# A change to a kernel

A Trainium2 kernel in raw Bass for eight cores. Each change is traced through the code before it is run; then its result is given, and at the end why.

## The inputs

From the reference program:

~~~python
kernel_name = 'mk_xattn_seq_d2_seqx_r2_369d7a'
~~~

The reference program's inputs, by name, type and shape, before any split over the cores:

~~~text
x: float32 [32, 256, 512]
ctx_512: float32 [32, 256, 256]
fside_BxSxS_0: float32 [32, 256, 256]
L0_xattn_a_ln1_g: float32 [512]
L0_xattn_a_ln1_b: float32 [512]
L0_xattn_a_ln2_g: float32 [256]
L0_xattn_a_ln2_b: float32 [256]
L0_xattn_a_Wq: float32 [512, 512]
L0_xattn_a_bq: float32 [512]
L0_xattn_a_Wk: float32 [256, 512]
L0_xattn_a_bk: float32 [512]
L0_xattn_a_Wv: float32 [256, 512]
L0_xattn_a_bv: float32 [512]
L0_xattn_a_Wo: float32 [512, 512]
L0_xattn_a_bo: float32 [512]
L0_xattn_v_ln1_g: float32 [512]
L0_xattn_v_ln1_b: float32 [512]
L0_xattn_v_ln2_g: float32 [256]
L0_xattn_v_ln2_b: float32 [256]
L0_xattn_v_Wq: float32 [512, 512]
L0_xattn_v_bq: float32 [512]
L0_xattn_v_Wk: float32 [256, 512]
L0_xattn_v_bk: float32 [512]
L0_xattn_v_Wv: float32 [256, 512]
L0_xattn_v_bv: float32 [512]
L0_xattn_v_Wo: float32 [512, 512]
L0_xattn_v_bo: float32 [512]
L0_xattn_ln_g: float32 [512]
L0_xattn_ln_b: float32 [512]
L0_xattn_fc_W: float32 [512, 512]
L0_xattn_fc_b: float32 [512]
L1_xattn_Wq: float32 [512, 512]
L1_xattn_bq: float32 [512]
L1_xattn_Wk: float32 [256, 512]
L1_xattn_bk: float32 [512]
L1_xattn_Wv: float32 [256, 512]
L1_xattn_bv: float32 [512]
L1_xattn_Wo: float32 [512, 512]
L1_xattn_bo: float32 [512]
~~~

## The kernel

This version passes the check below. Parts that the changes do not touch are left out, as marked.

~~~python
from contextlib import ExitStack
import concourse.bass as bass
from concourse import mybir
F32 = mybir.dt.float32
F32R = mybir.dt.float32r
ALU = mybir.AluOpType
ACT = mybir.ActivationFunctionType
AX = mybir.AxisListType
P = 128
EPS = 1e-5
HI, LO = 0, 1
N_CORES = 8
VECTORS = [(f"{k}_{name}", width) for k in ("a", "v")
           for name, width in (("g1", 512), ("b1", 512), ("g2", 256), ("b2", 256), ("bq", 512), ("bk", 512), ("bv", 512))]
VECTORS += [("1_bq", 512), ("1_bk", 512), ("1_bv", 512), ("ln_g", 512), ("ln_b", 512)]
ROWS = (("attn", 0, 2), ("fc", 32, 1), ("1", 64, 1))
KEY_WIDTH = 256 + 1
QK_WIDTH, QK_STRIDE, VO_WIDTH = 512 + 256, 512 + 256 + 8, 256 + 512
def build_kernel(nc, x, ctx, ctxT, fside, vectors, key_rows, rows, weights, fc_W, out):
    B, L, D = x.shape
    K, C = ctx.shape[1:]
    E = weights["a"]["qk"].shape[1] * P
    NT, NK, ND, NC, NE = L // P, K // P, D // P, C // P, E // P
    SCALE = float(E) ** -0.5
    ATT = ("a", "v", "1")
# ... lines 26 to 31 left out
    with ExitStack() as stack:
        def sb(name, shape, dt=F32, on=stack):
            return on.enter_context(nc.sbuf_tensor("t_" + name, shape, dt))
        def sem(name):
            return stack.enter_context(nc.semaphore(name))
        M = {k: sb(f"M_{k}", [P, 2, ND, C], F32R) for k in ATT}
# ... lines 38 to 46 left out
        banks = [stack.enter_context(nc.psum_tensor(f"bank{j}", [P, 512], F32)) for j in range(8)]
# ... lines 48 to 57 left out
        NS = 3 * 2
# ... lines 59 to 84 left out
        def pair(name, k):
            return sb(f"{name}_{k}", [P, 2, 2, 256], F32R)
# ... lines 87 to 97 left out
        cT |= {k: pair("cT", k) for k in "av"}
        A0, A1, A2, F0, F1, F2, N0, N1 = banks
        names = """
            x_loaded ctx_loaded fside_loaded ctx1_loaded ctxT1_loaded out0_stored out1_stored
# ... lines 102 to 118 left out
        names += """
            columns_loaded key_row_loaded bias_rows_loaded fc_loaded ident_ready ones_ready
            key_row_spread key_scale_ready key_bias_ready bk_ready G_done G_taken H_done M_high M_split O_high O_split
            m_raw_step m_step m_done m_shift_ready m_copied qk_step drift_ready level_ready
            u_step u_done u_copied row_scaled row_step row_done row_copied fc_high fc_split fc_row_step
        """.split()
        s = {n: sem(n) for n in names}
        def column(name, j=None):
            at, width = vector_at[name]
            return cols[:, at:at + width] if j is None else cols[:, at + j:at + j + 1]
        PIECES = {("qk", "a"): [(0, 1), (1, 2), (2, 3), (3, 4)]}
        def pieces(w, k):
            return PIECES.get((w, k), [(0, 2), (2, 4)])
        def loaded(engine, w, k, chunks=range(NE)):
            slot, uses = {"a": (0, 1), "v": (1, 1), "1": (0, 2)}[k]
            for j, (first, end) in enumerate(pieces(w, k)):
                if first <= chunks[-1] and chunks[0] < end:
                    engine.wait_ge(s[f"{w}_slot{slot}_{j}_loaded"], 16 * uses)
        def WqT(n, e):
            return raw_qk[n % 2][:, e, 0:D]
        def WkT(n, e, width=C):
            return raw_qk[n % 2][:, e, D:D + width]
        def WvT(n, e):
            return raw_vo[n % 2][:, e, 0:C]
        def Wo(n, e):
            return raw_vo[n % 2][:, e, C:VO_WIDTH]
        G_bank, H_bank = [[A0, A1, A2, F0], [A0, A1, A2, F0], [F0, F1]], [[F1, F2], [F1, F2], [F2, F0]]
        u_bank, small_bank, small_at = N0, [A1, A1, F1], [0, 4, 0]
        row_bank, fc_row_bank = {"v": N0, "1": F0}, N1
        def G_of(n, j):
            return G_bank[n][j][:, 0:C] if n < 2 else G_bank[n][j // 2][:, (j % 2) * C:(j % 2 + 1) * C]
        x_rows = x.rearrange("b (t p) d -> b p t d", p=P)
        ctx_rows = ctx.rearrange("b (t p) d -> b p t d", p=P)
        ctxT_rows = ctxT.rearrange("b (t p) d -> b p t d", p=P)
        fside_rows = fside.rearrange("b (t p) d -> b p t d", p=P)
        out_rows = out.rearrange("b (t p) d -> b p t d", p=P)
        SUM_STEPS = ND
        ROW_ADDS = [[(0, 0, 3), (1, 1, 4), (2, 2, 5), (3, 3, 6)], [(0, 4, 9), (1, 5, 10), (2, 6, 11), (3, 7, 12)],
                    [(1, 8, 14), (2, 9, 15), (3, 10, 16)]]
        ROW_STEP_OF = {number: step for adds in ROW_ADDS for _, number, step in adds}
        ROW_KEYS = [(1, 2), (7, 8)]
        ROW_DONE = {"v": 13, "1": 17}
        def row_slot(number):
            return [row_term[:, 0, :], row_term[:, 1, :], rows_of(ctx1_in), rows_of(ctxT1_in)][number % 4]
        ITERATIONS = [(0, "NTAW"), (1, "NTAF"), (2, "NTAFZ"), (3, "AFZ")]
        LAST = B - 1
        assert B == len(ITERATIONS)
        WARM_UP = 9
        def row_tile(t):
            return t * P, P
        def in_tile(tile, half, span):
            return tile[:, half, :, span[0]:span[0] + span[1]]
        def in_bank(bank, span, chunks=2):
            return bank[:, 0:chunks * span[1]].rearrange("p (c l) -> p c l", c=chunks)
        def layer_rows(f):
            return x_in if f == LAST else y
        def layer_keys(f):
            return (kT["v"], rows_split["a"], cT["a"]) if f == LAST else (kT["1"], rows_split["1"], cT["1"])
        def halves(tile, part, half):
            return tile[:, part, 2 * half:2 * half + 2, :].rearrange("p c l -> p (c l)")
        def flat(tile, part):
            return tile[:, part, :, :].rearrange("p c l -> p (c l)")
        def rows_of(tile):
            return tile[:, :, :].rearrange("p c l -> p (c l)")
        def fold_v_was_read(engine):
            engine.wait_ge(s["H_done"], 2)
            engine.wait_ge(s["m_raw_step"], 2 * NE)
            engine.wait_ge(s["row_scaled"], 2 * NE)
            engine.wait_ge(s["m_done"], 2)
            engine.wait_ge(s["G_taken"], 2)
            engine.wait_ge(s["qk_step"], 3)
            engine.wait_ge(s["M_split"], 2)
        def fold_1_was_read(engine):
            engine.wait_ge(s["H_done"], 3)
            engine.wait_ge(s["u_done"], 1)
            engine.wait_ge(s["m_done"], 3)
            engine.wait_ge(s["row_done"], 3)
            engine.wait_ge(s["fc_split"], 1)
# ... lines 197 to 199 left out
            def load_weights(w, n, k, which):
                target = (raw_qk[n % 2][:, :, 0:QK_WIDTH], raw_vo[n % 2][:, :, :])[w == "vo"]
                for j, (first, end) in enumerate(pieces(w, k)):
                    if j in which:
                        sp.dma_start(target[:, first:end, :],
                                     weights[k][w][:, first:end, :]).then_inc(s[f"{w}_slot{n % 2}_{j}_loaded"], 16)
            def load_batch(n):
                sp.wait_ge(s["a_hat_ready"], n)
                sp.dma_start(ctx_in[:, :, :], ctx_rows[n]).then_inc(s["ctx_loaded"], 16)
                sp.wait_ge(s["v_hat_ready"], n)
                sp.dma_start(fside_in[:, :, :], fside_rows[n]).then_inc(s["fside_loaded"], 16)
                if n > 0:
                    sp.wait_ge(s["x_bias_ready"], n)
                    sp.wait_ge(s["x_hat_ready"], n)
                sp.dma_start(x_in[:, :, :], x_rows[n]).then_inc(s["x_loaded"], 16)
            def load_context(f):
                if f == 0:
                    sp.wait_ge(s["row_step"], ROW_STEP_OF[10])
                else:
                    sp.wait_ge(s["rows_1_split"], f)
                sp.dma_start(ctx1_in[:, :, :], ctx_rows[f]).then_inc(s["ctx1_loaded"], 16)
                if f > 0:
                    sp.wait_ge(s["kT_1_split"], f)
                sp.dma_start(ctxT1_in[:, :, :], ctxT_rows[f]).then_inc(s["ctxT1_loaded"], 16)
            def store(z):
                for t in range(NT):
                    sp.wait_ge(s[f"z{t}_ready"], z + 1)
                    sp.dma_start(out_rows[z, :, t], layer_rows(z)[:, t, :]).then_inc(s[f"out{t}_stored"], 16)
# ... lines 228 to 258 left out
        def _(pe):
            PASSES = ((HI, HI), (HI, LO), (LO, HI))
            HIGH_LEFT, LOW_LEFT = PASSES[:2], PASSES[2:]
            HIGH_RIGHT, LOW_RIGHT = PASSES[::2], PASSES[1:2]
            def product3(out, left, right, chunks, passes=PASSES):
                last = passes[-1] if passes in (PASSES, LOW_LEFT, LOW_RIGHT) else None
                for c in range(chunks):
                    for h, g in passes:
                        mm = pe.matmul(out, left(h, c), right(g, c), start=c == 0 and (h, g) == (HI, HI),
                                       stop=c == chunks - 1 and (h, g) == last)
                return mm
            def project(bank, k, source, passes=PASSES, parts=range(NC)):
                for j in parts:
                    at = (j - parts[0]) * L
                    mm = product3(bank[:, at:at + L], lambda h, c: M[k][:, h, c, j * P:(j + 1) * P],
                                  lambda g, c: source[:, g, c, :], ND, passes)
                return mm
            def scores(bank, k, keys, tiles=range(NT), first=0, passes=PASSES):
                for t in tiles:
                    at = first + (t - tiles[0]) * K
                    mm = product3(bank[:, at:at + K], lambda h, c: qT[k][:, h, c, t * P:(t + 1) * P],
                                  lambda g, c: keys[:, g, c, :], NC, passes)
                return mm
            def turn(bank, blocks):
                for j, b in enumerate(blocks):
                    mm = pe.transpose(bank[:, j * P:(j + 1) * P], b, ident[:, :])
                return mm
            def turned_probs(k, tiles=range(NT)):
                return [probs[k][:, t, c * P:(c + 1) * P] for c in range(NK) for t in tiles]
            def mix(bank, k, key_rows, passes=PASSES, parts=range(NC), first=0):
                for j in parts:
                    at = first + (j - parts[0]) * L
                    mm = product3(bank[:, at:at + L], lambda h, c: key_rows[:, h, c, j * P:(j + 1) * P],
                                  lambda g, c: pT[k][:, g, c, :], NK, passes)
                return mm
            def turned_half(tile, half):
                return [tile[:, t, c * P:(c + 1) * P] for c in (2 * half, 2 * half + 1) for t in range(NT)]
            def turned_rows(tile, t):
                return [tile[:, t, c * P:(c + 1) * P] for c in range(ND)]
            def turned_keys(tile):
                return [tile[:, t, c * P:(c + 1) * P] for c in range(NC) for t in range(NK)]
            def attention_out(bank, t):
                for k in "av":
                    for c in range(NC):
                        for h, g in ((HI, HI), (HI, LO), (LO, HI)):
                            mm = pe.matmul(bank[:, :], cT[k][:, h, c, t * P:(t + 1) * P], Wvo[k][:, g, c, :],
                                           start=k == "a" and c == 0 and (h, g) == (HI, HI),
                                           stop=k == "v" and c == NC - 1 and (h, g) == (LO, HI))
                return mm
            def product_rows(bank, tile, t, weight, chunks, passes=PASSES):
                return product3(bank[:, :], lambda h, c: tile[:, h, c, t * P:(t + 1) * P],
                                lambda g, c: weight[:, g, c, :], chunks, passes)
            def turn_x(n):
                pe.wait_ge(s["ident_ready"], 2)
                pe.wait_ge(s["x_hat_ready"], n + 1)
                turn(N0, turned_half(x_hat, 0)).then_inc(s["xT0_done"], 1)
                turn(N1, turned_half(x_hat, 1)).then_inc(s["xT1_done"], 1)
            def turn_keys(n):
                pe.wait_ge(s["a_hat_ready"], n + 1)
                pe.wait_ge(s["xT0_split"], n + 1)
                turn(N0, turned_keys(a_hat)).then_inc(s["kT_a_done"], 1)
                pe.wait_ge(s["v_hat_ready"], n + 1)
                pe.wait_ge(s["xT1_split"], n + 1)
                turn(N1, turned_keys(v_hat)).then_inc(s["kT_v_done"], 1)
            def fold(out, left, right, chunks=range(NE)):
                for e in chunks:
                    mm = pe.matmul(out, left(e), right(e), start=e == 0, stop=e == NE - 1)
                return mm
            def fold_M(n, k):
                pe.wait_ge(s["bk_ready"], n + 1)
                for first, end in pieces("qk", k):
                    loaded(pe, "qk", k, range(first, end))
                    for j in range(ND):
                        mm = fold(G_bank[n][j][:, 0:KEY_WIDTH], lambda e: WqT(n, e)[:, j * P:(j + 1) * P],
                                  lambda e: WkT(n, e, KEY_WIDTH), range(first, end))
                mm.then_inc(s["G_done"], 1)
            def fold_M_half(n, k, half):
                loaded(pe, "qk", k)
                for j in (2 * half, 2 * half + 1):
                    mm = fold(G_of(n, j), lambda e: WqT(n, e)[:, j * P:(j + 1) * P], lambda e: WkT(n, e))
                mm.then_inc(s["G_done"], 1)
            def fold_O(n, k, j, chunks=range(NE)):
                loaded(pe, "vo", k, chunks)
                mm = fold(H_bank[n][j][:, :], lambda e: WvT(n, e)[:, j * P:(j + 1) * P], lambda e: Wo(n, e), chunks)
                if j == NC - 1 and chunks[-1] == NE - 1:
                    mm.then_inc(s["H_done"], 1)
            def spread_key_row():
                pe.wait_ge(s["key_row_loaded"], 16)
                for j, row_banks in enumerate(((F1, N0), (F2, N1))):
                    for row, bank in enumerate(row_banks):
                        pe.matmul(bank[:, 0:KEY_WIDTH], ones[0:1, :], key_row[0:1, j, row, :],
                                  start=True, stop=True).then_inc(s["key_row_spread"], 1)
            def fold_u():
                pe.wait_ge(s["u_step"], NE)
                pe.matmul(u_bank[:, :], ones[:, :], u_part[:, :], start=True, stop=True).then_inc(s["u_done"], 1)
            def fold_m(n, k):
                if n < 2:
                    pe.wait_ge(s["m_step"], (n + 1) * SUM_STEPS)
                    pe.wait_ge(s["qk_step"], 2 * n + 2)
                    part, last = m_part[k], qk[k][:, :]
                else:
                    pe.wait_ge(s["m_raw_step"], 3 * NE)
                    part, last = m_raw, m_raw[:, C:KEY_WIDTH]
                small, at = small_bank[n], small_at[n]
                pe.matmul(small[:, at + NC:at + NC + 1], ones[:, :], last, start=True, stop=True)
                for j in range(NC):
                    mm = pe.matmul(small[:, at + j:at + j + 1], part[:, j * P:(j + 1) * P], ones[:, 0:1],
                                   start=True, stop=True)
                mm.then_inc(s["m_done"], 1)
            def fold_row(k):
                pe.wait_ge(s["row_step"], ROW_DONE[k])
                pe.matmul(row_bank[k][:, :], ones[:, :], row_part[:, :], start=True, stop=True).then_inc(s["row_done"], 1)
            pe.wait_ge(s["ones_ready"], 1)
            for _ in range(WARM_UP):
                pe.matmul(A2[:, 0:P], ones[:, :], ones[:, :], start=True, stop=True)
            spread_key_row()
            fold_M(0, "a")
            pe.wait_ge(s["key_scale_ready"], 2)
            fold_O(0, "a", 0, (0, 1))
            fold_O(0, "a", 1, (0, 1))
            fold_O(0, "a", 0, (2, 3))
            fold_O(0, "a", 1, (2, 3))
            pe.wait_ge(s["G_taken"], 1)
            fold_M(1, "v")
            pe.wait_ge(s["key_bias_ready"], 2)
            turn_x(0)
            pe.wait_ge(s["O_split"], 1)
            pe.wait_ge(s["row_step"], ROW_KEYS[0][-1])
            fold_O(1, "v", 0)
            fold_O(1, "v", 1)
            pe.wait_ge(s["G_taken"], 2)
            fold_m(0, "a")
            fold_m(1, "v")
            pe.wait_ge(s["M_split"], 1)
            pe.wait_ge(s["xT0_split"], 1)
            pe.wait_ge(s["xT1_split"], 1)
            project(A0, "a", xT).then_inc(s["q_a_done"], 1)
            turn_keys(0)
            pe.wait_ge(s["M_split"], 2)
            pe.wait_ge(s["m_copied"], 2)
            project(A1, "v", xT).then_inc(s["q_v_done"], 1)
            pe.wait_ge(s["q_a_split"], 1)
            pe.wait_ge(s["kT_a_split"], 1)
            scores(A2, "a", kT["a"]).then_inc(s["s_a_done"], 1)
            fold_M_half(2, "1", 0)
            fold_row("v")
            pe.wait_ge(s["q_v_split"], 1)
            pe.wait_ge(s["kT_v_split"], 1)
            scores(A0, "v", kT["v"]).then_inc(s["s_v_done"], 1)
            pe.wait_ge(s["O_split"], 2)
            pe.wait_ge(s["row_step"], ROW_KEYS[1][-1])
            fold_M_half(2, "1", 1)
            pe.wait_ge(s["fc_row_step"], ND + 1)
            pe.matmul(fc_row_bank[:, :], ones[:, :], fc_part[:, :], start=True, stop=True).then_inc(s["row_done"], 1)
            pe.wait_ge(s["probs_a"], 1)
            turn(A1, turned_probs("a")).then_inc(s["pT_a_done"], 1)
            fold_O(2, "1", 0)
            pe.wait_ge(s["probs_v"], 1)
            turn(A2, turned_probs("v")).then_inc(s["pT_v_done"], 1)
            pe.wait_ge(s["row_copied"], 1)
            fold_u()
            pe.wait_ge(s["rows_a_split"], 1)
            pe.wait_ge(s["pT_a_split"], 1)
            mix(A0, "a", rows_split["a"]).then_inc(s["c_a_done"], 1)
            pe.wait_ge(s["M_high"], 2 * ND + 1)
            pe.wait_ge(s["M_split"], 3)
            fold_O(2, "1", 1, (0, 1))
            pe.wait_ge(s["rows_v_split"], 1)
            pe.wait_ge(s["pT_v_split"], 1)
            mix(A1, "v", rows_split["v"]).then_inc(s["c_v_done"], 1)
            fold_O(2, "1", 1, (2, 3))
            pe.wait_ge(s["c_a_split"], 1)
            pe.wait_ge(s["c_v_split"], 1)
# ... lines 432 to 434 left out
            turn_x(1)
            fold_m(2, "1")
            attention_out(A1, 1).then_inc(s["attn1_done"], 1)
            turn_keys(1)
            for i, stages in ITERATIONS[1:]:
# ... lines 440 to 453 left out
                if "F" in stages:
                    pe.wait_ge(s["m_copied"], 3)
                    pe.wait_ge(s["o_hat_ready"], NT * f + 1)
                    turn(F1, turned_rows(o_hat, 0)).then_inc(s["oT0_done"], 1)
                    if "Z" in stages:
                        pe.wait_ge(s["c_1_split"], z + 1)
                    pe.wait_ge(s["o_hat_ready"], NT * f + 2)
                    turn(F2, turned_rows(o_hat, 1)).then_inc(s["oT1_done"], 1)
                if "Z" in stages:
                    pe.wait_ge(s["kT_a_split"], a + 1)
                    pe.wait_ge(s["kT_v_split"], a + 1)
                    product_rows(N0, cT["1"], 0, Wvo["1"], NC).then_inc(s["z0_done"], 1)
                    product_rows(N1, cT["1"], 1, Wvo["1"], NC).then_inc(s["z1_done"], 1)
                pe.wait_ge(s["q_a_split"], a + 1)
                pe.wait_ge(s["kT_a_split"], a + 1)
# ... lines 469 to 474 left out
                if "F" in stages:
                    pe.wait_ge(s["fc_split"], 1)
                    pe.wait_ge(s["row_copied"], 3)
                    for t, bank in ((0, F0), (1, F1)):
                        pe.wait_ge(s[f"oT{t}_split"], f + 1)
                        product_rows(bank, oT, t, Wfc, ND).then_inc(s[f"fc{t}_done"], 1)
# ... lines 481 to 502 left out
                if "F" in stages:
                    pe.wait_ge(s["yT0_split"], f + 1)
                    pe.wait_ge(s["yT1_split"], f + 1)
                    project(F1, "1", yT).then_inc(s["q_1_done"], 1)
                if i == LAST:
                    break
# ... lines 509 to 533 left out
            pe.wait_ge(s["z0_ready"], z)
            product_rows(N0, oT, 0, Wfc, ND, HIGH_LEFT)
            pe.wait_ge(s["o0_ready"], f + 1)
            pe.wait_ge(s["o_hat_ready"], NT * f + 2)
            turn(A2, turned_rows(o_hat, 1)).then_inc(s["oT1_done"], 1)
            pe.wait_ge(s["oT0_split"], f + 1)
            product_rows(N0, oT, 0, Wfc, ND, LOW_LEFT).then_inc(s["fc0_done"], 1)
            pe.wait_ge(s["oT1_high"], f + 1)
            pe.wait_ge(s["z1_ready"], z)
            product_rows(N1, oT, 1, Wfc, ND, HIGH_LEFT)
            pe.wait_ge(s["oT1_split"], f + 1)
            product_rows(N1, oT, 1, Wfc, ND, LOW_LEFT).then_inc(s["fc1_done"], 1)
            pe.wait_ge(s["y0_ready"], f + 1)
            turn(A0, turned_rows(layer_rows(f), 0)).then_inc(s["yT0_done"], 1)
# ... lines 548 to 560 left out
            project(A2, "1", yT, LOW_RIGHT, [0]).then_inc(s["q_1_done"], 1)
            project(N1, "1", yT, PASSES, [1]).then_inc(s["q_1_done"], 1)
            pe.wait_ge(s["pT_1_split"], g + 1)
            mix(F2, "1", rows_split["1"], LOW_RIGHT, [0])
# ... lines 565 to 567 left out
            pe.wait_ge(s["kT_1_split"], f + 1)
            scores(F1, "1", keys, [0], passes=HIGH_LEFT)
            pe.wait_ge(s["q_1_split"], f + NC)
            scores(F1, "1", keys, [0], passes=LOW_LEFT).then_inc(s["s_1_done"], 1)
            scores(N0, "1", keys, [1]).then_inc(s["s_1_done"], 1)
            pe.wait_ge(s["c_1_high"], z + 1)
            product_rows(A0, cT["1"], 0, Wvo["1"], NC, HIGH_LEFT)
            for t, bank in ((0, F0), (1, N1)):
                pe.wait_ge(s["exp_1"], f + 1 + t)
                turn(bank, turned_probs("1", [t])).then_inc(s["pT_1_done"], 1)
# ... lines 578 to 588 left out
            pe.wait_ge(s["c_1_high"], f + NC)
            for t, bank in ((0, F1), (1, N0)):
                product_rows(bank, mixed, t, Wvo["1"], NC, HIGH_LEFT)
            pe.wait_ge(s["c_1_split"], f + NC)
            for t, bank in ((0, F1), (1, N0)):
                product_rows(bank, mixed, t, Wvo["1"], NC, LOW_LEFT).then_inc(s[f"z{t}_done"], 1)
        @block.scalar
        def _(act):
            def high(target, source, name, count):
                act.wait_ge(s[name + "_done"], count)
                act.copy(target, source).then_inc(s[name + "_high"], 1)
            def high_q(k, bank, count, parts=range(NC)):
                act.wait_ge(s["m_copied"], 1 + "av1".index(k))
                act.wait_ge(s[f"q_{k}_done"], count)
                for j in parts:
                    at = (j - parts[0]) * L
                    ins = act.activation(qT[k][:, HI, j, :], bank[:, at:at + L], ACT.Identity, bias=m[k][:, j:j + 1])
                ins.then_inc(s[f"q_{k}_high"], 1)
            def high_k(k, bank, count):
                act.wait_ge(s[f"kT_{k}_done"], count)
                act.activation(flat(kT[k], HI), bank[:, :], ACT.Identity,
                               bias=ones[:, 0:1]).then_inc(s[f"kT_{k}_high"], 1)
            def high_x(n):
                high(halves(xT, HI, 0), N0[:, :], "xT0", n + 1)
                high(halves(xT, HI, 1), N1[:, :], "xT1", n + 1)
            def high_keys(n):
                high_k("a", N0, n + 1)
                high_k("v", N1, n + 1)
            def high_rows(k, source, count):
                act.copy(flat(rows_split[k], HI), rows_of(source)).then_inc(s[f"rows_{k}_high"], 1)
            def exponentials(k, bank, count, tiles=range(NT)):
                act.wait_ge(s["bias_" + k], count)
                for t in tiles:
                    at = (t - tiles[0]) * K
                    ins = act.activation(probs[k][:, t, :], bank[:, at:at + K], ACT.Exp, scale=SCALE,
                                         bias=exp_bias[k][:, t:t + 1], accum_out=row_sum[k][:, t:t + 1])
                ins.then_inc(s["exp_" + k], 1)
            def normalise_o(f, t):
                act.wait_ge(s["o_offset_ready"], NT * f + t + 1)
                act.activation(o_hat[:, t, :], o[:, t, :], ACT.Identity, bias=o_offset[:, t:t + 1],
                               scale=o_rstd[:, t:t + 1]).then_inc(s["o_hat_ready"], 1)
            def scale_rows(n, k, chunks):
                numbers = {e: number for e, number, _ in ROW_ADDS[n]}
                for e in chunks:
                    loaded(act, "vo", k, (e,))
                    if e in numbers:
                        target = row_slot(numbers[e])
                        if numbers[e] >= 4:
                            act.wait_ge(s["row_step"], ROW_STEP_OF[numbers[e] - 4])
                    else:
                        target = row_part[:, :]
                        if n > 0:
                            act.wait_ge(s["row_done"], 1)
                    act.activation(target, Wo(n, e), ACT.Identity,
                                   scale=column(k + "_bv", e)).then_inc(s["row_scaled"], 1)
            def copy_u():
                act.wait_ge(s["u_done"], 1)
                act.copy(u["1"][:, :], u_bank[:, :]).then_inc(s["u_copied"], 1)
            def copy_row(bias, bank, count):
                act.wait_ge(s["row_done"], count)
                act.copy(bias[:, :], bank[:, :]).then_inc(s["row_copied"], 1)
            def weigh(k, count):
                act.wait_ge(s["inverse_" + k], count)
                for t in range(NT):
                    ins = act.activation(probs[k][:, t, :], probs[k][:, t, :], ACT.Copy, scale=inverse[k][:, t:t + 1])
                ins.then_inc(s["probs_" + k], 1)
            def take_key_row():
                for j, (k, bank) in enumerate((("a", F1), ("v", F2))):
                    act.wait_ge(s["key_row_spread"], 2 * j + 1)
                    act.copy(key_scale[k][:, :], bank[:, 0:KEY_WIDTH]).then_inc(s["key_scale_ready"], 1)
            def high_M(n, k):
                act.wait_ge(s["level_ready"], n + 1)
                for j in range(ND):
                    act.activation(M[k][:, HI, j, :], G_scaled[:, j, :], ACT.Identity,
                                   scale=column(k + "_g1", j), bias=level[k][:, j:j + 1])
                for j in range(ND):
                    act.wait_ge(s["m_step"], SUM_STEPS * n + j + 1)
                    act.activation(G_scaled[:, j, :], G_scaled[:, j, :], ACT.Identity, scale=column(k + "_g1", j),
                                   bias=level[k][:, j:j + 1]).then_inc(s["M_high"], 1)
            def copy_M(half):
                act.wait_ge(s["G_done"], 3 + half)
                for j in (2 * half, 2 * half + 1):
                    ins = act.copy(M["1"][:, HI, j, :], G_of(2, j))
                ins.then_inc(s["M_high"], 1)
            def high_O(n, k):
                act.wait_ge(s["H_done"], n + 1)
                for j in range(NC):
                    if k == "1":
                        ins = act.copy(Wvo[k][:, HI, j, :], H_bank[n][j][:, :])
                    else:
                        ins = act.activation(Wvo[k][:, HI, j, :], H_bank[n][j][:, :], ACT.Identity,
                                             scale=column(k + "_g2", j))
                ins.then_inc(s["O_high"], 1)
            act.wait_ge(s["ones_ready"], 1)
            act.activation(row_sum["1"][:, 0:1], ones[:, 0:1], ACT.Exp)
            take_key_row()
            act.wait_ge(s["columns_loaded"], 16)
            high_M(0, "a")
            scale_rows(0, "a", range(NE))
            high_O(0, "a")
            high_x(0)
            high_M(1, "v")
            scale_rows(1, "v", range(NE))
            high_O(1, "v")
            fold_v_was_read(act)
            high_q("a", A0, 1)
            high_k("a", N0, 1)
            high_k("v", N1, 1)
            high_rows("a", a_hat, 1)
            high_rows("v", v_hat, 1)
            high_q("v", A1, 1)
            act.wait_ge(s["fc_loaded"], 16)
            for j in range(ND):
                act.activation(Wfc[:, HI, j, :], raw_fc[:, j, :], ACT.Identity, scale=column("ln_g", j))
            exponentials("a", A2, 1)
            weigh("a", 1)
            copy_row(bias_attn, row_bank["v"], 1)
            act.wait_ge(s["fc_row_step"], ND)
            for j in range(ND):
                ins = act.activation(raw_fc[:, j, :], raw_fc[:, j, :], ACT.Identity, scale=column("ln_g", j))
            ins.then_inc(s["fc_high"], 1)
            copy_M(0)
            exponentials("v", A0, 1)
            weigh("v", 1)
            copy_M(1)
            copy_row(bias_fc, fc_row_bank, 2)
            high(flat(pT["a"], HI), A1[:, :], "pT_a", 1)
            scale_rows(2, "1", range(NE))
            high(flat(pT["v"], HI), A2[:, :], "pT_v", 1)
            copy_u()
            high(flat(cT["a"], HI), A0[:, :], "c_a", 1)
            high(flat(cT["v"], HI), A1[:, :], "c_v", 1)
            high_O(2, "1")
            high_x(1)
            high_keys(1)
            for i, stages in ITERATIONS[1:]:
# ... lines 725 to 743 left out
                if "F" in stages:
                    for t, bank in ((0, F1), (1, F2)):
                        high(in_tile(oT, HI, row_tile(t)), in_bank(bank, row_tile(t), ND), f"oT{t}", f + 1)
                    act.wait_ge(s["ctx1_loaded"], 16 * (f + 1))
# ... lines 748 to 768 left out
                if "F" in stages:
                    high_q("1", F1, f + 1)
                    exponentials("1", F2, f + 1)
                if "T" in stages:
# ... lines 773 to 776 left out
            keys, key_rows, mixed = layer_keys(f)
            high_q("1", F1, g + 1)
            act.wait_ge(s["ctx1_loaded"], 16 * (f + 1))
            act.wait_ge(s["c_a_done"], f + 1)
# ... lines 781 to 791 left out
            high(in_tile(yT, HI, row_tile(1)), in_bank(A1, row_tile(1), ND), "yT1", f + 1)
            for j, bank in enumerate((A2, N1)):
                high_q("1", bank, f + 1 + j, [j])
            high(flat(cT["1"], HI), F2[:, :], "c_1", z + 1)
            for t, bank in ((0, F1), (1, N0)):
                exponentials("1", bank, f + 1 + t, [t])
            for t, bank in ((0, F0), (1, N1)):
                high(in_tile(pT["1"], HI, row_tile(t)), in_bank(bank, row_tile(t)), "pT_1", f + 1 + t)
            act.wait_ge(s["attn1_done"], f + 1)
# ... lines 801 to 803 left out
        def _(dve):
            def low(target, source, high, name, count):
                dve.wait_ge(s[name + "_high"], count)
                dve.tensor_tensor(target, source, high, ALU.subtract).then_inc(s[name + "_split"], 1)
            def low_q(k, bank, count, parts=range(NC)):
                dve.wait_ge(s[f"q_{k}_high"], count)
                for j in parts:
                    at = (j - parts[0]) * L
                    ins = dve.scalar_tensor_tensor(out=qT[k][:, LO, j, :], in0=bank[:, at:at + L],
                                                   scalar=m[k][:, j:j + 1], in1=qT[k][:, HI, j, :],
                                                   op0=ALU.add, op1=ALU.subtract)
                ins.then_inc(s[f"q_{k}_split"], 1)
            def low_k(k, bank, count):
                dve.wait_ge(s[f"kT_{k}_high"], count)
                dve.scalar_tensor_tensor(out=flat(kT[k], LO), in0=bank[:, :], scalar=1.0, in1=flat(kT[k], HI),
                                         op0=ALU.add, op1=ALU.subtract).then_inc(s[f"kT_{k}_split"], 1)
            def low_x(n):
                low(halves(xT, LO, 0), N0[:, :], halves(xT, HI, 0), "xT0", n + 1)
                low(halves(xT, LO, 1), N1[:, :], halves(xT, HI, 1), "xT1", n + 1)
            def low_keys(n):
                low_k("a", N0, n + 1)
                low_k("v", N1, n + 1)
            def softmax_bias(k, bank, count, tiles=range(NT)):
                at = slice(tiles[0], tiles[-1] + 1)
                dve.wait_ge(s[f"s_{k}_done"], count)
                dve.tensor_reduce(top[k][:, at], bank[:, 0:len(tiles) * K].rearrange("p (t l) -> p t l", t=len(tiles)),
                                  AX.X, ALU.max).then_inc(s["top_" + k], 1)
                if k != "1":
                    dve.wait_ge(s["top_" + k], count)
                    dve.tensor_scalar(exp_bias[k][:, at], top[k][:, at], -SCALE, None,
                                      ALU.mult).then_inc(s["bias_" + k], 1)
                    return
                dve.wait_ge(s["top_" + k], 2 * count - 1)
                dve.scalar_tensor_tensor(out=total[k][:, at], in0=top[k][:, at], scalar=SCALE, in1=shift[k][:, at],
                                         op0=ALU.mult, op1=ALU.add).then_inc(s["top_" + k], 1)
                dve.wait_ge(s["top_" + k], 2 * count)
                dve.tensor_tensor(exp_bias[k][:, at], shift[k][:, at], total[k][:, at],
                                  ALU.subtract).then_inc(s["bias_" + k], 1)
            def invert(k, count, tiles=range(NT)):
                at = slice(tiles[0], tiles[-1] + 1)
                dve.wait_ge(s["exp_" + k], count)
                dve.reciprocal(inverse[k][:, at], row_sum[k][:, at]).then_inc(s["inverse_" + k], 1)
            def weigh(k, count):
                invert(k, count)
                dve.wait_ge(s["inverse_" + k], count)
                for t in range(NT):
                    ins = dve.tensor_scalar(probs[k][:, t, :], probs[k][:, t, :], inverse[k][:, t:t + 1], None, ALU.mult)
                ins.then_inc(s["probs_" + k], 1)
            def add_shift(source):
                dve.wait_ge(s["u_copied"], 1)
                for t in range(NT):
                    ins = dve.tensor_tensor_reduce(o_hat[:, t, :], source[:, t, :], u["1"][:, :], SCALE, u0["1"][:, 0:1],
                                                   ALU.mult, ALU.add, shift["1"][:, t:t + 1])
                ins.then_inc(s["shift_1"], 1)
            def take_moments_of_keys(n):
                dve.wait_ge(s["ctx_loaded"], 16 * (n + 1))
                for t in range(NK):
                    dve.bn_stats(stats[:, NT + t, :], ctx_in[:, t, :])
                dve.wait_ge(s["fside_loaded"], 16 * (n + 1))
                for t in range(NK):
                    dve.bn_stats(stats[:, NT + NK + t, :], fside_in[:, t, :])
            def take_moments_of_queries(n):
                dve.wait_ge(s["x_loaded"], 16 * (n + 1))
                for t in range(NT):
                    ins = dve.bn_stats(stats[:, t, :], x_in[:, t, :])
                ins.then_inc(s["moments_step"], 1)
            def finish_moments(n):
                dve.wait_ge(s["moments_step"], 2 * n + 1)
                if n > 0:
                    dve.wait_ge(s["v_hat_ready"], n)
                for j in range(NS):
                    ins = dve.bn_aggr(moments[:, j, :], stats[:, j, :])
                ins.then_inc(s["moments_step"], 1)
                dve.wait_ge(s["moments_step"], 2 * n + 2)
                dve.tensor_scalar(neg_mean[:, :], moments[:, :, 0], -1.0, None, ALU.mult)
                dve.tensor_scalar(var[:, :], moments[:, :, 1], EPS, None, ALU.add).then_inc(s["var_ready"], 1)
# ... lines 880 to 891 left out
            def add_fc(f, t, bank):
                dve.wait_ge(s["o_bias_ready"], NT * f + t + 1)
                dve.wait_ge(s[f"fc{t}_done"], f + 1)
                if 0 < f < LAST:
                    dve.wait_ge(s[f"out{t}_stored"], 16 * f)
                dve.tensor_tensor(layer_rows(f)[:, t, :], bank[:, :], o[:, t, :], ALU.add).then_inc(s[f"y{t}_ready"], 1)
            def add_output(z, t, bank, weighed):
                dve.wait_ge(s["y_bias_ready"], z + 1)
                dve.wait_ge(s["inverse_1"], weighed)
                dve.wait_ge(s[f"z{t}_done"], z + 1)
                rows_here = layer_rows(z)[:, t, :]
                dve.scalar_tensor_tensor(out=rows_here, in0=bank[:, :], scalar=inverse["1"][:, t:t + 1], in1=rows_here,
                                         op0=ALU.mult, op1=ALU.add).then_inc(s[f"z{t}_ready"], 1)
            def take_key_bias():
                for j, (k, bank) in enumerate((("a", N0), ("v", N1))):
                    dve.wait_ge(s["key_row_spread"], 2 * j + 2)
                    dve.wait_ge(s["key_scale_ready"], j + 1)
                    dve.tensor_tensor(key_bias[k][:, :], bank[:, 0:KEY_WIDTH], key_scale[k][:, :],
                                      ALU.subtract).then_inc(s["key_bias_ready"], 1)
# ... lines 911 to 924 left out
            def scale_raw_m(n, k):
                dve.wait_ge(s["m_raw_step"], NE * (n + 1))
                dve.wait_ge(s["key_bias_ready"], n + 1)
                if n > 0:
                    dve.wait_ge(s["G_taken"], n)
                dve.tensor_tensor(m_part[k][:, :], m_raw[:, 0:C], key_scale[k][:, 0:C], ALU.mult)
                dve.tensor_tensor_reduce(key_term[:, :], m_raw[:, :], key_bias[k][:, :], 1.0, 0.0,
                                         ALU.mult, ALU.add, qk_first[k][:, :]).then_inc(s["qk_step"], 1)
# ... lines 933 to 945 left out
            def sum_m(n, k):
                dve.wait_ge(s["G_taken"], n + 1)
                for j in range(ND):
                    if j > 0:
                        dve.wait_ge(s["m_step"], SUM_STEPS * n + j)
                    dve.scalar_tensor_tensor(out=m_part[k][:, :], in0=G_scaled[:, j, :], scalar=column(k + "_b1", j),
                                             in1=m_part[k][:, :], op0=ALU.mult, op1=ALU.add).then_inc(s["m_step"], 1)
                dve.tensor_tensor_reduce(qk_terms[:, :], column(k + "_b1"), drift[k][:, :], 1.0, qk_first[k][:, 0:1],
                                         ALU.mult, ALU.add, qk[k][:, :]).then_inc(s["qk_step"], 1)
            def low_M(n, k):
                for j in range(ND):
                    dve.wait_ge(s["M_high"], ND * n + j + 1)
                    ins = dve.tensor_tensor(M[k][:, LO, j, :], G_scaled[:, j, :], M[k][:, HI, j, :], ALU.subtract)
                ins.then_inc(s["M_split"], 1)
            def add_key_rows(n, k):
                dve.wait_ge(s["O_high"], n + 1)
                for j in range(NC):
                    step = ROW_KEYS[n][j]
                    if step == 1:
                        dve.tensor_scalar(row_part[:, :], H_bank[n][j][:, :], column(k + "_b2", j), None,
                                          ALU.mult).then_inc(s["row_step"], 1)
                        continue
                    dve.wait_ge(s["row_step"], step - 1)
                    dve.scalar_tensor_tensor(out=row_part[:, :], in0=H_bank[n][j][:, :], scalar=column(k + "_b2", j),
                                             in1=row_part[:, :], op0=ALU.mult, op1=ALU.add).then_inc(s["row_step"], 1)
            def add_bias_row(k, name):
                at, count = next((at, count) for n, at, count in ROWS if n == name)
                dve.wait_ge(s["bias_rows_loaded"], 48)
                dve.wait_ge(s["row_step"], ROW_DONE[k] - 1)
                part = slice(at, at + count)
                dve.tensor_tensor(row_part[part, :], row_part[part, :], bias_rows[part, :],
                                   ALU.add).then_inc(s["row_step"], 1)
            def sum_rows(target, chunk, weight, done):
                dve.tensor_scalar(target[:, :], chunk(0), weight(0), None, ALU.mult).then_inc(s[done], 1)
                for e in range(1, NE):
                    dve.wait_ge(s[done], e)
                    dve.scalar_tensor_tensor(out=target[:, :], in0=chunk(e), scalar=weight(e),
                                             in1=target[:, :], op0=ALU.mult, op1=ALU.add).then_inc(s[done], 1)
            def split_M(n, k, halves=(0, 1)):
                for half in halves:
                    dve.wait_ge(s["M_high"], ND * n + half + 1)
                    for j in (2 * half, 2 * half + 1):
                        ins = dve.tensor_tensor(M[k][:, LO, j, :], G_of(n, j), M[k][:, HI, j, :], ALU.subtract)
                if halves[-1] == 1:
                    ins.then_inc(s["M_split"], 1)
            def split_O(n, k):
                dve.wait_ge(s["O_high"], n + 1)
                for j in range(NC):
                    if k == "1":
                        ins = dve.tensor_tensor(Wvo[k][:, LO, j, :], H_bank[n][j][:, :], Wvo[k][:, HI, j, :], ALU.subtract)
                    else:
                        ins = dve.scalar_tensor_tensor(out=Wvo[k][:, LO, j, :], in0=H_bank[n][j][:, :],
                                                       scalar=column(k + "_g2", j), in1=Wvo[k][:, HI, j, :],
                                                       op0=ALU.mult, op1=ALU.subtract)
                ins.then_inc(s["O_split"], 1)
            def copy_m(n, k):
                small, at = small_bank[n], small_at[n]
                dve.wait_ge(s["m_done"], max(n + 1, 2))
                if k == "1":
                    dve.tensor_copy(m[k][:, :], small[:, at:at + NC])
                    dve.tensor_scalar(u0[k][:, :], small[:, at + NC:at + NC + 1], SCALE, None,
                                      ALU.mult).then_inc(s["m_copied"], 1)
                    return
                dve.tensor_scalar(m_shift[k][:, :], small[:, at + NC:at + NC + 1], 1.0 / C, None,
                                  ALU.mult).then_inc(s["m_shift_ready"], 1)
                dve.wait_ge(s["m_shift_ready"], n + 1)
                dve.tensor_scalar(m[k][:, :], small[:, at:at + NC], m_shift[k][:, 0:1], None,
                                  ALU.add).then_inc(s["m_copied"], 1)
            take_key_bias()
            dve.wait_ge(s["columns_loaded"], 16)
            sum_raw_m(0, "a")
            scale_raw_m(0, "a")
            take_G(0, "a")
            sum_m(0, "a")
            low_M(0, "a")
            take_moments_of_keys(0)
            take_moments_of_queries(0)
            finish_moments(0)
            add_key_rows(0, "a")
            split_O(0, "a")
            sum_raw_m(1, "v")
            scale_raw_m(1, "v")
            take_G(1, "v")
            low_x(0)
            sum_m(1, "v")
            low_M(1, "v")
            copy_m(0, "a")
            copy_m(1, "v")
            add_key_rows(1, "v")
            split_O(1, "v")
            n, a = 1, 0
            fold_v_was_read(dve)
            low_q("a", A0, 1)
            low_k("a", N0, 1)
            low_k("v", N1, 1)
            low_q("v", A1, 1)
            add_bias_row("v", "attn")
            softmax_bias("a", A2, 1)
            invert("a", 1)
            dve.wait_ge(s["fc_loaded"], 16)
            sum_rows(fc_part, lambda e: raw_fc[:, e, :], lambda e: column("ln_b", e), "fc_row_step")
            dve.wait_ge(s["bias_rows_loaded"], 48)
            dve.wait_ge(s["fc_row_step"], ND)
            dve.tensor_tensor(fc_part[32:33, :], fc_part[32:33, :], bias_rows[32:33, :], ALU.add).then_inc(s["fc_row_step"], 1)
            split_M(2, "1", (0,))
            softmax_bias("v", A0, 1)
            invert("v", 1)
            loaded(dve, "qk", "1")
            sum_rows(u_part, lambda e: WqT(2, e), lambda e: WkT(2, e, KEY_WIDTH)[:, C:KEY_WIDTH], "u_step")
            split_M(2, "1", (1,))
            low(flat(pT["a"], LO), A1[:, :], flat(pT["a"], HI), "pT_a", 1)
            take_moments_of_keys(1)
            take_moments_of_queries(1)
            finish_moments(1)
            low(flat(pT["v"], LO), A2[:, :], flat(pT["v"], HI), "pT_v", 1)
            low(flat(cT["a"], LO), A0[:, :], flat(cT["a"], HI), "c_a", 1)
            sum_raw_m(2, "1")
            low(flat(cT["v"], LO), A1[:, :], flat(cT["v"], HI), "c_v", 1)
            split_O(2, "1")
            add_attention(0, 0, A2)
            low_x(1)
            copy_m(2, "1")
            add_attention(0, 1, A1)
            low_keys(1)
            for i, stages in ITERATIONS[1:]:
# ... lines 1071 to 1079 left out
                if i == 1:
                    fold_1_was_read(dve)
                for t, bank in ((0, F1), (1, F2)):
                    low(in_tile(oT, LO, row_tile(t)), in_bank(bank, row_tile(t), ND), in_tile(oT, HI, row_tile(t)),
                        f"oT{t}", f + 1)
                if "N" in stages:
                    take_moments_of_queries(n)
                if "Z" in stages:
                    add_output(z, 0, N0, z + 1)
                softmax_bias("a", A2, a + 1)
                if "N" in stages:
                    finish_moments(n)
                if "Z" in stages:
                    add_output(z, 1, N1, z + 1)
                softmax_bias("v", A0, a + 1)
                weigh("a", a + 1)
                weigh("v", a + 1)
                add_fc(f, 0, F0)
                add_fc(f, 1, F1)
                low(flat(pT["a"], LO), A1[:, :], flat(pT["a"], HI), "pT_a", a + 1)
                low(flat(pT["v"], LO), A2[:, :], flat(pT["v"], HI), "pT_v", a + 1)
# ... lines 1101 to 1107 left out
                if i == LAST:
                    break
                low_q("1", F1, f + 1)
                dve.wait_ge(s["y1_ready"], f + 1)
                add_shift(y)
# ... lines 1113 to 1122 left out
            add_shift(y)
            low_q("1", F1, g + 1)
            add_attention(f, 0, A2)
            add_attention(f, 1, A1)
# ... lines 1127 to 1130 left out
            invert("1", g + 1)
            add_fc(f, 0, N0)
            add_fc(f, 1, N1)
            low(in_tile(yT, LO, row_tile(0)), in_bank(A0, row_tile(0), ND), in_tile(yT, HI, row_tile(0)), "yT0", f + 1)
            low(flat(pT["1"], LO), F0[:, :], flat(pT["1"], HI), "pT_1", g + 1)
            low(in_tile(yT, LO, row_tile(1)), in_bank(A1, row_tile(1), ND), in_tile(yT, HI, row_tile(1)), "yT1", f + 1)
            dve.wait_ge(s["y1_ready"], f + 1)
            add_shift(layer_rows(f))
            for j, bank in enumerate((A2, N1)):
                low_q("1", bank, f + 1 + j, [j])
            dve.wait_ge(s["shift_1"], f + 1)
            for t, bank in ((0, F1), (1, N0)):
                softmax_bias("1", bank, f + 1 + t, [t])
            low(flat(cT["1"], LO), F2[:, :], flat(cT["1"], HI), "c_1", z + 1)
            for t, bank in ((0, F0), (1, N1)):
                low(in_tile(pT["1"], LO, row_tile(t)), in_bank(bank, row_tile(t)), in_tile(pT["1"], HI, row_tile(t)),
                    "pT_1", f + 1 + t)
# ... lines 1148 to 1152 left out
            for t in range(NT):
                invert("1", f + 1 + t, [t])
            add_output(f, 0, F1, f + 1)
            add_output(f, 1, N0, f + 2)
        @block.gpsimd
        def _(pool):
# ... lines 1159 to 1165 left out
            def normalise(target, source, at):
                for t in range(2):
                    ins = pool.tensor_scalar(target[:, t, :], source[:, t, :], rstd[:, at + t:at + t + 1],
                                             offset[:, at + t:at + t + 1], ALU.mult, ALU.add)
                return ins
# ... lines 1171 to 1187 left out
            def scale_o(f, t):
                count, at = NT * f + t + 1, slice(t, t + 1)
                pool.wait_ge(s["o_var_ready"], count)
                pool.tensor_tensor(o_rstd[:, at], o_var[:, at], power[:, 0:1], ALU.pow).then_inc(s["o_rstd_ready"], 1)
                pool.wait_ge(s["o_rstd_ready"], count)
                pool.tensor_tensor(o_offset[:, at], o_neg_mean[:, at], o_rstd[:, at],
                                   ALU.mult).then_inc(s["o_offset_ready"], 1)
            def low(target, source, high, name, count):
                pool.wait_ge(s[name + "_high"], count)
                pool.tensor_tensor(target, source, high, ALU.subtract).then_inc(s[name + "_split"], 1)
            def low_rows(k, source, count):
                low(flat(rows_split[k], LO), rows_of(source), flat(rows_split[k], HI), "rows_" + k, count)
            def add_x_bias(a):
                pool.wait_ge(s["x_loaded"], 16 * (a + 1))
                pool.wait_ge(s["row_copied"], 1)
                if a > 0:
                    pool.wait_ge(s["o1_ready"], a)
                for t in range(NT):
                    ins = pool.tensor_tensor(x_bias[:, t, :], x_in[:, t, :], bias_attn[:, :], ALU.add)
                ins.then_inc(s["x_bias_ready"], 1)
            def add_o_bias(f, t):
                pool.wait_ge(s["o_hat_ready"], NT * f + t + 1)
                pool.wait_ge(s["row_copied"], 2)
                pool.tensor_tensor(o[:, t, :], o[:, t, :], bias_fc[:, :], ALU.add).then_inc(s["o_bias_ready"], 1)
            def add_y_bias(f):
                pool.wait_ge(s["yT1_done"], f + 1)
                pool.wait_ge(s["shift_1"], f + 1)
                rows_here = layer_rows(f)
                for t in range(NT):
                    ins = pool.tensor_tensor(rows_here[:, t, :], rows_here[:, t, :], bias_1[:, :], ALU.add)
                ins.then_inc(s["y_bias_ready"], 1)
            def place_key_bias(n, k):
                if n == 2:
                    pool.wait_ge(s["G_done"], 1)
                    pool.wait_ge(s["m_raw_step"], NE)
                pool.tensor_copy(raw_qk[n % 2][:, :, QK_WIDTH:QK_WIDTH + 1],
                                 column(k + "_bk").unsqueeze(2)).then_inc(s["bk_ready"], 1)
            def add_rows(n, chunks=range(NE)):
                for e, number, step in ROW_ADDS[n]:
                    if e not in chunks:
                        continue
                    pool.wait_ge(s["row_step"], step - 1)
                    pool.wait_ge(s["row_scaled"], NE * n + e + 1)
                    pool.tensor_tensor(row_part[:, :], row_part[:, :], row_slot(number),
                                       ALU.add).then_inc(s["row_step"], 1)
# ... lines 1233 to 1282 left out
def kernel(**inputs):
# ... lines 1284 to 1288 left out
    def dram(name, a, split=False):
        parts = np.split(np.asarray(a), N_CORES) if split else [a] * N_CORES
        for core, part in enumerate(parts):
            arrays[core][name] = np.ascontiguousarray(part)
        first = arrays[0][name]
        return nc.dram_tensor(name, first.shape, mybir.dt.from_np(first.dtype), kind="ExternalInput").ap()
# ... lines 1295 to 1315 left out
    out = nc.dram_tensor("out", x.shape, F32, kind="ExternalOutput").ap()
# ... lines 1317 to 1320 left out
~~~

## The check

Each version is built for the chip and then run in the instruction-level simulator with its race detector on. The run must end, and the outputs must be finite and agree with the reference within bounds. A version can fail by a data race, a semaphore race, a deadlock, NaN or inf, wrong values, a read of memory that it has not written, or a refusal by the build. The simulator fills memory that was never written with NaN and refuses most reads of bytes that still belong to an earlier tile.

## Change 1, to the kernel above

~~~diff
--- before.py
+++ after.py
@@ -385,15 +385,15 @@
             pe.wait_ge(s["O_split"], 1)
             pe.wait_ge(s["row_step"], ROW_KEYS[0][-1])
             fold_O(1, "v", 0)
-            fold_O(1, "v", 1)
             pe.wait_ge(s["G_taken"], 2)
             fold_m(0, "a")
-            fold_m(1, "v")
             pe.wait_ge(s["M_split"], 1)
             pe.wait_ge(s["xT0_split"], 1)
             pe.wait_ge(s["xT1_split"], 1)
             project(A0, "a", xT).then_inc(s["q_a_done"], 1)
             turn_keys(0)
+            fold_O(1, "v", 1)
+            fold_m(1, "v")
             pe.wait_ge(s["M_split"], 2)
             pe.wait_ge(s["m_copied"], 2)
             project(A1, "v", xT).then_inc(s["q_v_done"], 1)
@@ -689,11 +689,11 @@
             high_x(0)
             high_M(1, "v")
             scale_rows(1, "v", range(NE))
+            high_k("a", N0, 1)
+            high_k("v", N1, 1)
             high_O(1, "v")
             fold_v_was_read(act)
             high_q("a", A0, 1)
-            high_k("a", N0, 1)
-            high_k("v", N1, 1)
             high_rows("a", a_hat, 1)
             high_rows("v", v_hat, 1)
             high_q("v", A1, 1)
@@ -1000,7 +1000,7 @@
                 ins.then_inc(s["O_split"], 1)
             def copy_m(n, k):
                 small, at = small_bank[n], small_at[n]
-                dve.wait_ge(s["m_done"], max(n + 1, 2))
+                dve.wait_ge(s["m_done"], n + 1)
                 if k == "1":
                     dve.tensor_copy(m[k][:, :], small[:, at:at + NC])
                     dve.tensor_scalar(u0[k][:, :], small[:, at + NC:at + NC + 1], SCALE, None,
@@ -1030,14 +1030,14 @@
             sum_m(1, "v")
             low_M(1, "v")
             copy_m(0, "a")
+            low_k("a", N0, 1)
+            low_k("v", N1, 1)
             copy_m(1, "v")
             add_key_rows(1, "v")
             split_O(1, "v")
             n, a = 1, 0
             fold_v_was_read(dve)
             low_q("a", A0, 1)
-            low_k("a", N0, 1)
-            low_k("v", N1, 1)
             low_q("v", A1, 1)
             add_bias_row("v", "attn")
             softmax_bias("a", A2, 1)
~~~

### Trace

1. Hunks in order.
 - PE: `fold_O(1, "v", 1)` (bank F2, H_done) and `fold_m(1, "v")` (bank A1, m_done) move behind `project(A0, ...)` and `turn_keys(0)` (banks N0, N1).
 - ACT: `high_k("a", N0, 1)` and `high_k("v", N1, 1)` move ahead of `high_O(1, "v")` and of `fold_v_was_read(act)`. They write kT HI.
 - DVE `copy_m`: the wait drops from `max(n + 1, 2)` to `n + 1`. For n=0 this is 2 to 1; for n=1 and n=2 nothing changes. The bank is A1.
 - DVE order: both `low_k` calls move between `copy_m(0, "a")` and `copy_m(1, "v")`, also ahead of `fold_v_was_read(dve)`. They write kT LO.

2. Does the new order deadlock at the keys? PE reaches `turn_keys(0)` after M_split 1, xT0_split 1 and xT1_split 1. DVE supplies these in `low_M(0)` and `low_x(0)`, both before `copy_m(0)`. ACT reaches `high_k` after `high_M(1, "v")` and `scale_rows(1, "v")`. `high_M` wants level_ready 2 and m_step 5 to 8. `sum_m(1)` gives that m_step before `copy_m(0)`; the level_ready increment is not printed.

3. `scale_rows(1)` uses numbers 4 to 7, so it waits for row_step 3, 4, 5, 6. Pool makes these after row_step 2, which `add_key_rows(0, "a")` brings earlier on DVE. It needs nothing from `add_key_rows(1)`, which still follows. Closed.

4. Does DVE then stall at `copy_m(1)`? It waits m_done 2. PE gives that after `turn_keys(0)`, `fold_O(1, "v", 1)` and `fold_m(1)`. The last waits `m_step` 2*4 = 8 and `qk_step` 4, both incremented in `sum_m(1)`. `high_O(1)` waits H_done 2, from the moved `fold_O`, which needs only the vo load. PE's next `m_copied` 2 follows `copy_m(1)`. No cycle appears.

5. Counts: `high_q("a")` waits m_copied 1 and `high_q("v")` waits 2, and `copy_m` still increments in the order a, v. The kT_*_high and kT_*_split counts keep one increment each. `scores(A2, "a", ...)` still waits kT_a_split 1, so N0 is not rewritten by `fold_row("v")` before `low_k` has read it: that call follows the scores on PE. Closed.

6. Is A1 protected when m is copied? `small_bank` is [A1, A1, F1] and `small_at` is [0, 4, 0]. With NC = 2, `fold_m(0)` writes A1 columns 0 to 2 and `fold_m(1)` writes columns 4 to 6. All lie in the same 2 KiB bank and on all four quadrants. `copy_m(0)` now starts at m_done 1 and reads A1 twice: column 2 for m_shift, then columns 0 to 1 in `dve.tensor_scalar(m[k][:, :], small[:, at:at + NC], ...)`.

7. What keeps the PE writes of `fold_m(1)` behind those reads? PE waits between the two folds are M_split 1, xT0_split, xT1_split, a_hat_ready, v_hat_ready, the vo load, m_step 8 and qk_step 4. Every DVE increment among them comes before `copy_m(0)` in the DVE queue. The first PE wait on its result is `pe.wait_ge(s["m_copied"], 2)`, after `fold_m(1)`. The removed `max(..., 2)` made DVE wait for both folds, so no write to A1 could coincide. Now nothing orders them. The PSUM page of the Trainium skill says a TensorE write and a VectorE read in one bank and quadrant collide even on disjoint columns, and asks for guards by bank. The matmuls of `project(A0)` and the turns usually give distance in time, but that is no order. This is a finding.

8. Is kT free when `high_k` writes it before `fold_v_was_read`? That helper demands H_done 2, m_done 2, M_split 2 and others, which suggests that the tiles behind it reuse fold storage. If kT lay over raw_vo of slot 1, `fold_O(1, "v", 1)` would still be reading it. The allocation lines are left out, so this cannot be settled. Any overlap here with storage still being read would also be unordered access.

9. Is the moved `fold_O(1, "v", 1)` safe in F2? Its earlier contents, H chunk 1 of layer a, are covered by PE's waits O_split 1 and row_step 2. They stand before `fold_O(1, "v", 0)`. Closed.

10. Weighing: no deadlock or stale count is found, and the values would be right on a lucky schedule. The pair of step 7 is unordered on every schedule, with step 8 as a possible second instance of the same kind. The forecast is a data race, in bank A1, between `fold_m(1, "v")` and `copy_m(0, "a")`.

Verdict before the run: it fails with a data race (chance of passing: 10 in 100).

### Result

The version failed with a data race.

~~~text
PsumBankConflict: PSUM bank conflict (core 0): PE WRITE(bank1) and the earlier DVE READ(bank1) both use PSUM bank 1, partitions 0-31, and nothing orders them: the earlier instruction is DVE instruction #84 and engine PE is only synchronized with DVE instructions through #78.
Prior Instruction I-1975 : DVE TensorScalarPtr wait:S[m_shift_ready]>=1 out=[dt.float32@t_m_a_set:[[2, 128], [1, 2]]] in=[dt.float32@bank1_set:[[512, 128], [1, 2]], dt.float32@t_m_shift_a_set:[[1, 128], [1, 1]]] op0=AluOpType.add reverse0=False op1=AluOpType.bypass reverse1=False apply_transpose=False is_tensor_scalar_addr=False is_scalar_tensor_tensor=False is_tensor_tensor_scan=False negate_second_output=False  update:S[m_copied]++1
Current Instruction I-278 :  PE Matmult wait:S[qk_step]>=4 out=[dt.float32@bank1_set+6:[[512, 128], [1, 1]]] in=[dt.float32@t_qk_v_set:[[1, 128], [1, 1]], dt.float32@t_ones_set:[[128, 128], [1, 128]]] start_tensor_calc=True stop_tensor_calc=True tile_size=(128, 128) tile_position=(0, 0) 
Prior Instruction Traceback:
  File
~~~

## Trying a fix

Step 7 found it: `copy_m(0, "a")`, DVE instruction #84, reads bank1 (A1), while PE, synchronized with DVE only through #78 by `qk_step` 4, starts `fold_m(1, "v")` there. PE needs `m_copied` 1, which ends both reads, before that fold; restoring the `max` would undo the early copy.

~~~diff
--- before.py
+++ after.py
@@ -394,4 +394,5 @@
             turn_keys(0)
             fold_O(1, "v", 1)
+            pe.wait_ge(s["m_copied"], 1)
             fold_m(1, "v")
             pe.wait_ge(s["M_split"], 2)
~~~

`m_copied` 1 comes from the second read of A1, which itself waits for the first through `m_shift_ready`, so every write of the second fold follows both. `copy_m(0, "a")` needs only `m_done` 1, given earlier on PE, so no cycle arises. The remaining risk is step 8: `high_k` and `low_k` now write kT ahead of `fold_v_was_read`, and the left-out allocation may place kT over storage still being read. That second fault is about as likely as a pass. Chance of passing: 52 in 100.

The patched version passed the check.

The pass confirms that the new `m_copied` wait orders the second fold behind both reads of A1, and that no deadlock follows; the patched version was not run on a chip. The patch cures the fault. It gives up the overlap of `fold_m(1, "v")` with `copy_m(0, "a")`. Restoring the `max` in `copy_m` would also order them, at the price of the early copy. The kT risk in the forecast was a guess at left-out lines.

## Why change 1 failed

The PSUM page of the Trainium skill says that a TensorE write and a VectorE read in one bank and quadrant raise an error and spoil the read when they coincide, even at disjoint columns. Before the change, the `max` held the first copy until both folds were done. On hardware the read could return wrong data if the two overlap in time (not run).

The trace in hindsight. The forecast was right: step 7 decided it, with the columns of step 6.

Step 3 leaned on an inference about the row order, and its Pool call sites are left out. Step 2 rested on an unprinted `level_ready` increment. Step 8 left the place of kT open. The patched version keeps the same early `high_k` and `low_k`, and it passes, so the check finds no race there; the doubt is settled for the simulator.

To carry over. When a wait that covered two matmul groups is lowered so that the first result is read early, check whether the second group writes the same PSUM bank and quadrant, even at other columns, and whether PE waits for that read first.
